# A change to a kernel

A Trainium2 kernel in raw Bass. Each change is traced through the code before it is run; then its result is given, and at the end why.

## The kernel

This version passes the check below. Parts that the changes do not touch are left out, as marked.

~~~python
from contextlib import ExitStack
import concourse.bass as bass
from concourse import mybir
ALU = mybir.AluOpType
ACT = mybir.ActivationFunctionType
F32 = mybir.dt.float32
F32R = mybir.dt.float32r
BF16 = mybir.dt.bfloat16
I32 = mybir.dt.int32
U32 = mybir.dt.uint32
AX_X = mybir.AxisListType.X
def gated_block(nc, x, ctx_in, group_prob, mask, g_xattn, g_ffn, wq, bq, wk, bk, wv, bv, wo, bo,
                ln_gamma, ln_beta, router_w, gate_up_w, down_w, sh_gate_up_w, sh_down_w, out):
    P = 128
    B, S, D = x.shape
    S2 = ctx_in.shape[1]
    KP = S2 + S2 % 2
    H, DH = 16, D // 16
    G = 4
    HG = H // G
    TPB = S // P
    NT = B * TPB
    TOK = B * S
    E, F = down_w.shape[0], down_w.shape[1]
    FS = sh_down_w.shape[0]
    FC = F // P
    TOPK = 2
    PAIRS = TOPK * NT
    SLOT_TILES = TOK * TOPK // P + E - 1
    JC = SLOT_TILES + SLOT_TILES % 2
    EPS = 1e-5
    NV = 2
    SP = 3 * P // G
    QU = 2 * P
    QSCALE = float(DH) ** -0.5
    assert D == P and FS == P and H == G * HG and HG * KP <= 512
    x_tiles, gp_tiles, mask_tiles, out_tiles = ([a[b].rearrange("(p t) d -> p t d", p=P) for b in range(B)]
                                                for a in (x, group_prob, mask, out))
    normed_dram = nc.dram_tensor("normed_rows", (TOK, D), F32, kind="Internal").ap()
    chosen_dram = nc.dram_tensor("chosen_rows", (TOPK * TOK + SLOT_TILES * P, D), F32, kind="Internal").ap()
    with ExitStack() as ctx:
        def sb(name, shape, dt=F32):
            return ctx.enter_context(nc.sbuf_tensor(name, shape, dt))
        attention = ExitStack()
        def at(name, shape, dt=F32):
            return attention.enter_context(nc.sbuf_tensor(name, shape, dt))
        def sem(name):
            return ctx.enter_context(nc.semaphore(name))
        quad = ctx.enter_context(nc.psum_tensor("banks0to3", [P, 4, 512], F32))
        bank = [quad[:, i, :] for i in range(4)] + \
            [ctx.enter_context(nc.psum_tensor(f"bank{i}", [P, 512], F32))[:] for i in range(4, 8)]
# ... lines 52 to 89 left out
        part_b = at("part_b", [SP, HG], I32)
        headsel = at("headsel", [SP, HG])
        stats = at("stats", [P, NT, 6])
        meanvar = at("meanvar", [P, NT, 2])
        veps = at("veps", [P, NT])
        rstd = at("rstd", [P, NT])
        q_stack = at("q_stack", [SP, G, TOK], F32R)
        ctxT = at("ctxT", [P, B, S2])
        k_stack = at("k_stack", [SP, G, B, HG, KP], F32R)
        v_pad = at("v_pad", [S2, B, G, HG, HG, DH])
        neg = at("neg", [P, NT, S2])
        neg_hi = at("neg_hi", [P, NT, KP], F32R)
        neg_lo = at("neg_lo", [P, NT, KP], F32R)
        bo_g = at("bo_g", [P, D])
        top = at("top", [P, 2, H])
        prob = at("prob", [P, 2, H, S2])
        probT = at("probT", [P, 2, HG, G, P])
        sums = at("sums", [P, 2, H])
        rsum = at("rsum", [P, 2, H])
        rsum_wide = at("rsum_wide", [P, 2, H, DH])
        rsumT = at("rsumT", [P, 2, P])
        attT = at("attT", [P, 2, P])
        start_up = ExitStack()
        def early(name, shape, dt=F32):
            return start_up.enter_context(nc.sbuf_tensor(name, shape, dt))
        ctx_sb = early("ctx_sb", [S2, B, D])
        wk_sb = early("wk_sb", [P, D])
        wk3 = early("wk3", [P, G, 3, P // G])
        k_full = early("k_full", [SP, G, B, S2])
        k_hi = early("k_hi", [SP, G, B, S2], F32R)
        start_up.close()
        shifted = at("shifted", [P, 2, H, S2])
        attention.close()
        stats2 = sb("stats2", [P, NT, 6])
# ... lines 124 to 175 left out
        gate = sb("gate", [P, 2, F])
        silu = sb("silu", [P, 2, F])
        hid = sb("hid", [P, 2, F])
        hidT = sb("hidT", [P, 2, F])
        y_all = sb("y_all", [P, SLOT_TILES, D])
        chosen = sb("chosen", [P, TOPK, NT, D])
        sum1 = x_sb
        shared = sb("shared", [P, TOK])
        result = z2
        def columns(e):
            return slice(e * 2 * F, (e + 1) * 2 * F)
        names = """x_in0 x_in1 ctx_in k_in v_in q_in col_in bias_in gp_in mask_in0 mask_in1 small_in sh_in gate_in
            whigh_s wlow_s down_in const iota_s headsel_s ident_s identr_s
            stats_s mv_s veps_s rstd_s z_s zT_ps zT_sb q_ps qhi_s qlo_s
            ctxT_ps ctxT_sb wq3_s wk3_s k_ps bkq_s kf_s khi_s klo_s ks_s0 ks_s1 kz_s v_ps vz_s v_s neg_s0 neg_s1 neg1_s negz_s tanh_s bog_s xb_s
            score_s max_s shift_s exp_s prob_s pt_ps pt_sb o_ps r_ps r_sb sum_s rsum_s rwide_s
            att_s y_ps x1_s st2_s mv2_s ve2_s rs2_s ve3_s rs3_s rr_s z2_s z2_out x2_ps x2_s
            log_ps dstep gap_s egap_s member_s rank_ps cnt_ps vals_s list_ps list_s expert_s
            shg_ps shc_s shsilu_s shh_s shd_ps base_s
            xg_s0 xg_s1 xg_s2 xg_s3 xgT_ps xf_s xh_s xgT_s gu_ps clip_s silu_s hid_s hT_ps hT_s yy_ps yy_s
            scat_s shared_s chosen_s00 chosen_s01 chosen_s10 chosen_s11 sum1_s result_s out_s""".split() + [f"gu_in{e}" for e in range(E)]
        s = {n: sem(n) for n in names}
        block = ctx.enter_context(nc.Block())
        HEAD, UNROLL = 4, 4
        ROUNDS = (SLOT_TILES - 2 - HEAD) // UNROLL
        assert HEAD % UNROLL == 0
        def pipeline(engine, step):
            for j in range(-2, HEAD):
                step(j, j % UNROLL, j // UNROLL)
            with engine.Fori(0, ROUNDS) as i:
                for v in range(UNROLL):
                    step(i * UNROLL + (HEAD + v), v, i + HEAD // UNROLL)
            for j in range(HEAD + UNROLL * ROUNDS, SLOT_TILES + 3):
                step(j, j % UNROLL, j // UNROLL)
        def exists(j, ahead):
            return not isinstance(j, int) or 0 <= j + ahead < SLOT_TILES
        @block.sync
        def _(sp):
# ... lines 214 to 216 left out
            for dst, v in ((bk_sb, bk), (bq_sb, bq)):
                for a in range(3):
                    with nc.allow_non_contiguous_dma(reason="a bias on the partitions of its rows"):
                        sp.dma_start(dst[32 * a:32 * a + 32, :], v.rearrange("(g r) -> r g", g=G))\
                            .then_inc(s["bias_in"], 16)
# ... lines 222 to 224 left out
            sp.dma_start(wv_sb[:], wv).then_inc(s["v_in"], 16)
            sp.dma_start(bv_sb[:], bv.rearrange("(a d) -> a d", a=1).to_broadcast([S2, D])).then_inc(s["v_in"], 16)
            sp.dma_start(gates_sb[:, 0:1], g_xattn.rearrange("(a d) -> a d", a=1).to_broadcast([P, 1]))\
                .then_inc(s["gate_in"], 16)
            sp.dma_start(gates_sb[:, 1:2], g_ffn.rearrange("(a d) -> a d", a=1).to_broadcast([P, 1]))\
                .then_inc(s["gate_in"], 16)
            sp.dma_start(bo_sb[:], bo.rearrange("(a d) -> a d", a=1).to_broadcast([P, D])).then_inc(s["gate_in"], 16)
            for b in range(B):
                sp.dma_start(gp_sb[:, b * TPB:(b + 1) * TPB, :], gp_tiles[b]).then_inc(s["gp_in"], 16)
# ... lines 234 to 260 left out
        def _(pool):
# ... lines 262 to 273 left out
            pool.tensor_copy(ident_r[:], ident[:]).then_inc(s["identr_s"], 1)
            pool.memset(k_stack[:, :, :, :, S2:KP].bitcast(F32), 0.0).then_inc(s["kz_s"], 1)
            pool.memset(v_pad[:], 0.0).then_inc(s["vz_s"], 1)
            pool.iota(part_col[:], [[0, PAIRS]], base=0, channel_multiplier=1).then_inc(s["iota_s"], 1)
# ... lines 278 to 288 left out
            pool.wait_ge(s["mask_in1"], 16)
            pool.tensor_scalar(neg[:, second], mask_sb[:, second], -1.0, 1e9, ALU.add, ALU.mult).then_inc(s["neg1_s"], 1)
            pool.wait_ge(s["neg1_s"], 1)
            pool.tensor_copy(neg_hi[:, second, 0:S2], neg[:, second]).then_inc(s["neg_s1"], 1)
            pool.wait_ge(s["neg_s1"], 1)
            pool.tensor_tensor(neg_lo[:, second, 0:S2], neg[:, second], neg_hi[:, second, 0:S2].bitcast(F32),
                               ALU.subtract).then_inc(s["neg_s1"], 1)
            pool.wait_ge(s["klo_s"], 1)
            pool.wait_ge(s["kf_s"], G)
            pool.wait_ge(s["headsel_s"], 1)
            for g in range(G):
                pool.tensor_tensor(k_stack[:, g, 1, :, 0:S2], k_full[:, g, 1:2, :].to_broadcast([SP, HG, S2]),
                                   headsel[:].rearrange("p (i a) -> p i a", a=1).to_broadcast([SP, HG, S2]),
                                   ALU.mult).then_inc(s["ks_s1"], 1)
            assert E == NT
            def weights_low(n):
                pool.wait_ge(s["whigh_s"], 2 * (n + 1))
                pool.tensor_tensor(gu_low[:, columns(n)], gu_low[:, columns(n)].bitcast(F32),
                                   gu_high[:, columns(n)].bitcast(F32), ALU.subtract).then_inc(s["wlow_s"], 1)
            pool.wait_ge(s["gp_in"], 16 * B)
            for t in range(NT):
                u = t % 2
                pool.wait_ge(s["exp_s"], t + 1)
                if t >= 2:
                    pool.wait_ge(s["pt_ps"], HG * (t - 1))
                pool.tensor_tensor(prob[:, u], shifted[:, u], gp_sb[:, t:t + 1, :].to_broadcast([P, H, S2]),
                                   ALU.mult).then_inc(s["prob_s"], 1)
                weights_low(t)
                if t == 1:
                    pool.wait_ge(s["bog_s"], 1)
                    pool.wait_ge(s["x_in0"], 16)
                    pool.wait_ge(s["x_in1"], 16)
                    pool.tensor_tensor(xb[:], x_sb[:], bo_g[:].rearrange("p (a d) -> p a d", a=1).to_broadcast([P, NT, D]),
                                       ALU.add).then_inc(s["xb_s"], 1)
            for b in range(B):
                half = slice(b * TPB, (b + 1) * TPB)
                pool.wait_ge(s["ve2_s"], b + 1)
                pool.tensor_tensor(rr[:, half], veps2[:, half], neghalf[:, half], ALU.pow).then_inc(s["rr_s"], 1)
            pool.wait_ge(s["z2_out"], 16 * B)
            pool.wait_ge(s["list_s"], 1)
            def gather(j):
                if j >= 4:
                    pool.wait_ge(s["xgT_ps"], j - 3)
                pool.indirect_dma_start(xg[:, j % 4, :], None, normed_dram,
                                        bass.IndirectOffsetOnAxis(ap=gidx[:, j:j + 1], axis=0))\
                    .then_inc(s[f"xg_s{j % 4}"], 16)
            def scatter(j):
                pool.wait_ge(s["yy_s"], j + 1)
                if j == 0:
                    pool.wait_ge(s["list_s"], 2)
                pool.indirect_dma_start(chosen_dram, bass.IndirectOffsetOnAxis(ap=sidx[:, j:j + 1], axis=0),
                                        y_all[:, j, :], None).then_inc(s["scat_s"], 16)
            LAG = 8
            for j in range(SLOT_TILES):
                gather(j)
                if j == SLOT_TILES // 2:
                    pool.wait_ge(s["shared_s"], B)
                    pool.wait_ge(s["x1_s"], NT)
                    pool.tensor_tensor(base[:], shared[:].rearrange("p (t d) -> p t d", t=NT), x1[:], ALU.add)\
                        .then_inc(s["base_s"], 1)
                if j >= LAG:
# ... lines 350 to 353 left out
        def _(act):
            act.dma_start(ctx_sb[:], ctx_in.rearrange("b k d -> k b d")).then_inc(s["ctx_in"], 16)
            act.dma_start(wk_sb[:], wk).then_inc(s["k_in"], 16)
            def evac(dst, src):
                return act.activation(dst, src, ACT.Copy)
            def thrice(dst, src):
                return act.activation(dst[:], src[:].rearrange("p (g a r) -> p g a r", g=G, a=1)
                                      .to_broadcast([P, G, 3, P // G]), ACT.Copy)
            act.wait_ge(s["k_in"], 16)
            thrice(wk3, wk_sb).then_inc(s["wk3_s"], 1)
# ... lines 364 to 373 left out
            for g in range(G):
                act.activation(k_full[:, g], bank[2 + g // 2][0:SP, (g % 2) * B * S2:(g % 2 + 1) * B * S2]
                               .rearrange("p (b k) -> p b k", b=B), ACT.Identity, bias=bkq[:, g:g + 1], scale=QSCALE)\
                    .then_inc(s["kf_s"], 1)
            def q_round(n):
                for g in range(G):
                    act.wait_ge(s["q_ps"], n * G + g + 1)
                    act.activation(q_stack[:, g, n * QU:(n + 1) * QU], bank[4 + g][0:SP, 0:QU],
                                   ACT.Identity, bias=bq_sb[:, g:g + 1]).then_inc(s["qhi_s"], 1)
            act.wait_ge(s["bias_in"], 96)
            q_round(0)
            act.wait_ge(s["gate_in"], 48)
            act.activation(tanh_g[:], gates_sb[:], ACT.Tanh).then_inc(s["tanh_s"], 1)
            def weights_high(n, half):
                act.wait_ge(s[f"gu_in{n}"], 16)
                part = slice((2 * n + half) * F, (2 * n + half + 1) * F)
                evac(gu_high[:, part], gu_low[:, part].bitcast(F32)).then_inc(s["whigh_s"], 1)
            def exp_tile(t):
                u = t % 2
                act.wait_ge(s["shift_s"], t + 1)
                act.activation(shifted[:, u], shifted[:, u], ACT.Exp).then_inc(s["exp_s"], 1)
            def back_tile(t):
                u = t % 2
                for i in range(HG):
                    act.wait_ge(s["pt_ps"], HG * t + i + 1)
                    if i == 0 and t >= 2:
                        act.wait_ge(s["o_ps"], t - 1)
                    evac(probT[0:S2, u, i], bank[4 + i % 2][0:S2, :].rearrange("p (g q) -> p g q", g=G))\
                        .then_inc(s["pt_sb"], 1)
                    if i == 1 and t + 2 < NT:
                        weights_high(t + 2, 0)
                if t + 2 < NT:
                    exp_tile(t + 2)
                    weights_high(t + 2, 1)
                act.wait_ge(s["r_ps"], t + 1)
                if t >= 2:
                    act.wait_ge(s["att_s"], t - 1)
                evac(rsumT[:, u], bank[6 + u][:, P:2 * P]).then_inc(s["r_sb"], 1)
            for t in range(NT + 2):
                if t < 3:
                    q_round(t + 1)
                if t >= 2:
                    back_tile(t - 2)
                elif t < NT:
                    exp_tile(t)
                    weights_high(t, 0)
                    weights_high(t, 1)
            act.wait_ge(s["col_in"], 32)
            for b in range(B):
                act.wait_ge(s["x2_ps"], b + 1)
                act.activation(x2T[:, b * S:(b + 1) * S], bank[b], ACT.Identity, bias=col_sb[:, 1:2],
                               scale=col_sb[:, 0:1]).then_inc(s["x2_s"], 1)
            act.wait_ge(s["gap_s"], 1)
            act.activation(egap[:], gap[:], ACT.Exp).then_inc(s["egap_s"], 1)
            for b in range(B):
                act.wait_ge(s["shc_s"], b + 1)
                act.activation(sh_silu[:, b * S:(b + 1) * S], sh_gate[:, b * S:(b + 1) * S], ACT.Silu)\
                    .then_inc(s["shsilu_s"], 1)
            def rows_high(j, u):
                act.wait_ge(s["xf_s"], j + 1)
                if not isinstance(j, int) or j > 1:
                    act.wait_ge(s["gu_ps"], (j - 1) * 2)
                evac(xgT_hi[:, u], xgT[:, u]).then_inc(s["xh_s"], 1)
            def silu_tile(j, u):
                act.wait_ge(s["clip_s"], j + 1)
                act.activation(silu[:, u], gate[:, u], ACT.Silu).then_inc(s["silu_s"], 1)
            def hidden_copy(j, u):
                act.wait_ge(s["hT_ps"], j + 1)
                evac(hidT[:, u], bank[6]).then_inc(s["hT_s"], 1)
            def y_tile(j, u):
                act.wait_ge(s["yy_ps"], j + 1)
                evac(y_all[:, bass.ds(j, 1), :].rearrange("p a d -> p (a d)"), bank[7][:, 0:D]).then_inc(s["yy_s"], 1)
            def shared_tile(b):
                act.wait_ge(s["shd_ps"], b + 1)
                act.activation(shared[:, b * S:(b + 1) * S], bank[1], ACT.Copy, scale=tanh_g[:, 1:2])\
                    .then_inc(s["shared_s"], 1)
            def act_step(j, r, n):
                if exists(j, -2):
                    hidden_copy(j - 2, r % 2)
                if exists(j, -3):
                    y_tile(j - 3, (r + 1) % 2)
                if exists(j, 0):
                    silu_tile(j, r % 2)
                if exists(j, 2):
                    rows_high(j + 2, r % 2)
                if isinstance(j, int) and j in (0, 2):
                    shared_tile(j // 2)
            pipeline(act, act_step)
        @block.tensor
        def _(pe):
# ... lines 464 to 468 left out
            def rows_transposed(b):
                pe.wait_ge(s["z_s"], TPB * (b + 1))
                for t in range(TPB):
                    m = pe.transpose(bank[b][:, t * P:(t + 1) * P], z_sb[:, b * TPB + t, :], ident[:])
                m.then_inc(s["zT_ps"], 1)
# ... lines 474 to 496 left out
            def values():
                pe.wait_ge(s["v_in"], 32)
                pe.wait_ge(s["qlo_s"], G + 1)
                pe.wait_ge(s["qhi_s"], G + 1)
                for b in range(B):
                    m = pe.matmul(bank[4][0:S2, b * D:(b + 1) * D], ctxT[:, b, :], wv_sb[:], start=True, stop=True)
                m.then_inc(s["v_ps"], 1)
            queries(0)
            def scores(t):
                b = t // TPB
                if t == 0:
                    pe.wait_ge(s["identr_s"], 1)
                    pe.wait_ge(s["negz_s"], 2)
                    pe.wait_ge(s["kz_s"], 1)
                    pe.wait_ge(s["kf_s"], G)
                    pe.wait_ge(s["zT_sb"], B)
                if t % TPB == 0:
                    pe.wait_ge(s[f"neg_s{b}"], 2)
                    pe.wait_ge(s[f"ks_s{b}"], G)
                if t * P % QU == 0:
                    pe.wait_ge(s["qlo_s"], (t * P // QU + 1) * G)
                    pe.wait_ge(s["qhi_s"], (t * P // QU + 1) * G)
                if t > 0:
                    pe.wait_ge(s["shift_s"], t)
                for g in range(G):
                    dst = bank[g][:, 0:HG * KP]
                    for n, part in enumerate((neg_hi, neg_lo)):
                        pe.matmul(dst, ident_r[:], part[:, t:t + 1, :].to_broadcast([P, HG, KP]),
                                  start=(n == 0), stop=False)
                    m = pe.matmul(dst, q_stack[:, g, t * P:(t + 1) * P],
                                  k_stack[:, g, b].rearrange("p i k -> p (i k)"), start=False, stop=True)
                m.then_inc(s["score_s"], 1)
            def attend(t):
                b, u = t // TPB, t % 2
                pe.wait_ge(s["prob_s"], t + 1)
                if t == 0:
                    pe.wait_ge(s["v_s"], B * HG)
                    pe.wait_ge(s["qlo_s"], TOK // QU * G)
                    pe.wait_ge(s["qhi_s"], TOK // QU * G)
                def turn(i):
                    k = HG * t + i
                    if k >= 2:
                        pe.wait_ge(s["pt_sb"], k - 1)
                    for g in range(G):
                        m = pe.transpose(bank[4 + i % 2][0:S2, g * P:(g + 1) * P], prob[:, u, G * g + i, :], ident[:])
                    m.then_inc(s["pt_ps"], 1)
                def weigh(i):
                    pe.wait_ge(s["pt_sb"], HG * t + i + 1)
                    if i == 0 and t >= 2:
                        pe.wait_ge(s["x1_s"], t - 1)
                    for g in range(G):
                        m = pe.matmul(bank[6 + u][32 * g:32 * g + 32, 0:P],
                                      v_pad[:, b, g, i].rearrange("p a d -> p (a d)"), probT[0:S2, u, i, g, :],
                                      start=(i == 0), stop=(i == HG - 1))
                    return m
                turn(0)
                turn(1)
                for i in range(HG):
                    m = weigh(i)
                    if i + 2 < HG:
                        turn(i + 2)
                    elif i + 2 == HG and t + 3 < NT:
                        scores(t + 3)
                m.then_inc(s["o_ps"], 1)
                pe.wait_ge(s["rwide_s"], t + 1)
                pe.transpose(bank[6 + u][:, P:2 * P], rsum_wide[:, u].rearrange("p h d -> p (h d)"), ident[:])\
                    .then_inc(s["r_ps"], 1)
            def project(t):
                pe.wait_ge(s["att_s"], t + 1)
                if t == 0:
                    pe.wait_ge(s["small_in"], 32)
                pe.matmul(bank[6 + t % 2][:, 2 * P:2 * P + D], attT[:, t % 2], wo_sb[:], start=True, stop=True).then_inc(s["y_ps"], 1)
            for n in range(3):
                scores(n)
                queries(n + 1)
                if n == 0:
                    values()
            for t in range(2, NT + 3):
# ... lines 575 to 578 left out
            def logits(b):
                pe.wait_ge(s["z2_s"], TPB * (b + 1))
                for t in range(TPB):
                    m = pe.transpose(bank[b][:, t * P:(t + 1) * P], z2[:, b * TPB + t, :], ident[:])
                m.then_inc(s["x2_ps"], 1)
                pe.wait_ge(s["x2_s"], b + 1)
                for t in range(b * TPB, (b + 1) * TPB):
                    m = pe.matmul(bank[2][:, t * E:(t + 1) * E], x2T[:, t * P:(t + 1) * P], router_sb[:],
                                  start=True, stop=True)
                m.then_inc(s["log_ps"], 1)
            def shared_up(b):
                if b == 0:
                    pe.wait_ge(s["sh_in"], 32)
                pe.matmul(bank[b], shgu_sb[:, 0:FS], x2T[:, b * S:(b + 1) * S], start=True, stop=True)
                pe.matmul(bank[4 + b], shgu_sb[:, FS:2 * FS], x2T[:, b * S:(b + 1) * S], start=True, stop=True)\
                    .then_inc(s["shg_ps"], 1)
# ... lines 595 to 601 left out
            for t in range(NT - 1):
                n = NT - 1 - t
                pe.matmul(bank[3][:, (t + 1) * E:NT * E], ones[:], member[:, t:t + 1, :].to_broadcast([P, n, E]),
                          start=(t == 0), stop=False, skip_group_check=True)
            m = pe.matmul(rank, earlier[:], member[:].rearrange("p t e -> p (t e)"), start=False, stop=True,
# ... lines 607 to 615 left out
            def shared_down(b):
                pe.wait_ge(s["shh_s"], b + 1)
                pe.wait_ge(s["shc_s"], B)
                if b > 0:
                    pe.wait_ge(s["shared_s"], b)
                for t in range(TPB):
                    m = pe.matmul(bank[1][:, t * D:(t + 1) * D], sh_hT[:, (b * TPB + t) * P:(b * TPB + t + 1) * P],
                                  shdown_sb[:], start=True, stop=True)
                m.then_inc(s["shd_ps"], 1)
            def rows_tile(j, nth, r):
                pe.wait_ge(s[f"xg_s{r}"], nth * 16)
                if not isinstance(j, int) or j > 0:
                    pe.wait_ge(s["xf_s"], j)
                pe.transpose(bank[0][:, 0:P], xg[:, r], ident[:]).then_inc(s["xgT_ps"], 1)
            def products(out, high, low, first, n):
                pe.matmul(out, high, gu_high[:, bass.ds(first, n)], start=True, stop=False)
                pe.matmul(out, high, gu_low[:, bass.ds(first, n)], start=False, stop=False)
                return pe.matmul(out, low, gu_high[:, bass.ds(first, n)], start=False, stop=True)
            def gate_up_tile(j, u):
                e = pe.value_load(exp_i[0:1, bass.ds(j, 1)], min_val=0, max_val=E - 1)
                pe.wait_ge(s["xgT_s"], j + 1)
                products(bank[2 + u], xgT_hi[:, u], xgT_lo[:, u], e * (2 * F), F).then_inc(s["gu_ps"], 1)
                products(bank[4 + u], xgT_hi[:, u], xgT_lo[:, u], e * (2 * F) + F, F).then_inc(s["gu_ps"], 1)
            def down_tile(j, u):
                e = pe.value_load(exp_i[0:1, bass.ds(j, 1)], min_val=0, max_val=E - 1)
                pe.wait_ge(s["hT_s"], j + 1)
                if not isinstance(j, int) or j > 0:
                    pe.wait_ge(s["yy_s"], j)
                for c in range(FC):
                    m = pe.matmul(bank[7][:, 0:D], hidT[:, u, c * P:(c + 1) * P],
                                  down_sb[:, bass.ds(e * (FC * D) + c * D, D)], start=(c == 0), stop=(c == FC - 1))
                m.then_inc(s["yy_ps"], 1)
            def hidden_tile(j, u):
                pe.wait_ge(s["hid_s"], j + 1)
                if not isinstance(j, int) or j > 0:
                    pe.wait_ge(s["hT_s"], j)
                for c in range(FC):
                    m = pe.transpose(bank[6][:, c * P:(c + 1) * P], hid[:, u, c * P:(c + 1) * P], ident[:])
                m.then_inc(s["hT_ps"], 1)
# ... lines 655 to 658 left out
            def pe_step(j, r, n):
                if exists(j, 2):
                    rows_tile(j + 2, n + (r + 2) // 4 + 1, (r + 2) % 4)
                if exists(j, 0):
                    gate_up_tile(j, r % 2)
                if isinstance(j, int) and j in (0, 2):
                    shared_down(j // 2)
                if exists(j, -2):
                    if isinstance(j, int) and j == 2:
                        pe.wait_ge(s["list_s"], 1)
                    down_tile(j - 2, r % 2)
# ... lines 670 to 673 left out
        def _(dve):
            steps = [0]
            def step(ins):
                steps[0] += 1
                ins.then_inc(s["dstep"], 1)
                dve.wait_ge(s["dstep"], steps[0])
            def layer_stats(b):
                dve.wait_ge(s[f"x_in{b}"], 16)
                tiles = range(b * TPB, (b + 1) * TPB)
                for t in tiles:
                    dve.bn_stats(stats[:, t, :], x_sb[:, t, :]).then_inc(s["stats_s"], 1)
                for t in tiles:
                    dve.wait_ge(s["stats_s"], t + 1)
                    dve.bn_aggr(meanvar[:, t, :], stats[:, t, :]).then_inc(s["mv_s"], 1)
                dve.wait_ge(s["mv_s"], TPB * (b + 1))
                half = slice(b * TPB, (b + 1) * TPB)
                dve.tensor_scalar(veps[:, half], meanvar[:, half, 1], EPS, None, ALU.add).then_inc(s["veps_s"], 1)
            def normalised(b):
                dve.wait_ge(s["rstd_s"], b + 1)
                for t in range(b * TPB, (b + 1) * TPB):
                    dve.tensor_scalar(z_sb[:, t, :], x_sb[:, t, :], meanvar[:, t, 0:1], rstd[:, t:t + 1],
                                      ALU.subtract, ALU.mult).then_inc(s["z_s"], 1)
            layer_stats(0)
            layer_stats(1)
            dve.memset(neg_hi[:, :, S2:KP].bitcast(F32), 0.0).then_inc(s["negz_s"], 1)
            dve.memset(neg_lo[:, :, S2:KP].bitcast(F32), 0.0).then_inc(s["negz_s"], 1)
            dve.wait_ge(s["iota_s"], 2)
            step(dve.tensor_scalar(part_b[:], part_i[:], 3, HG - 1, ALU.logical_shift_right, ALU.bitwise_and))
# ... lines 702 to 704 left out
            dve.wait_ge(s["bias_in"], 96)
            dve.tensor_scalar(bkq[:], bk_sb[:], QSCALE, None, ALU.mult).then_inc(s["bkq_s"], 1)
            dve.wait_ge(s["mask_in0"], 16)
            first = slice(0, TPB)
            step(dve.tensor_scalar(neg[:, first], mask_sb[:, first], -1.0, 1e9, ALU.add, ALU.mult))
            dve.tensor_copy(neg_hi[:, first, 0:S2], neg[:, first]).then_inc(s["neg_s0"], 1)
            dve.wait_ge(s["neg_s0"], 1)
            dve.tensor_tensor(neg_lo[:, first, 0:S2], neg[:, first], neg_hi[:, first, 0:S2].bitcast(F32), ALU.subtract)\
                .then_inc(s["neg_s0"], 1)
            dve.wait_ge(s["kf_s"], G)
            low = slice(2 * P // G, SP)
            dve.tensor_copy(k_hi[low], k_full[low]).then_inc(s["khi_s"], 1)
            dve.wait_ge(s["khi_s"], 1)
            dve.tensor_tensor(k_full[low], k_full[low], k_hi[low].bitcast(F32), ALU.subtract).then_inc(s["klo_s"], 1)
            dve.wait_ge(s["klo_s"], 1)
            dve.wait_ge(s["headsel_s"], 1)
            for g in range(G):
                dve.tensor_tensor(k_stack[:, g, 0, :, 0:S2], k_full[:, g, 0:1, :].to_broadcast([SP, HG, S2]),
                                  headsel[:].rearrange("p (i a) -> p i a", a=1).to_broadcast([SP, HG, S2]),
                                  ALU.mult).then_inc(s["ks_s0"], 1)
            def q_low(n):
                mid = slice(P // G, 2 * P // G)
                for g in range(G):
                    dve.wait_ge(s["qhi_s"], n * G + g + 1)
                    q_mid = q_stack[mid, g, n * QU:(n + 1) * QU]
                    dve.scalar_tensor_tensor(out=q_mid, in0=bank[4 + g][mid, 0:QU],
                                             scalar=bq_sb[mid, g:g + 1], in1=q_mid.bitcast(F32), op0=ALU.add,
                                             op1=ALU.subtract).then_inc(s["qlo_s"], 1)
            def values_padded():
                dve.wait_ge(s["v_ps"], 1)
                dve.wait_ge(s["v_in"], 32)
                dve.wait_ge(s["vz_s"], 1)
                for b in range(B):
                    for i in range(HG):
                        dve.tensor_tensor(
                            v_pad[:, b, :, i, i, :],
                            bank[4][0:S2, b * D:(b + 1) * D].rearrange("p (g i d) -> p g i d", g=G, i=HG)[:, :, i, :],
                            bv_sb[:].rearrange("p (g i d) -> p g i d", g=G, i=HG)[:, :, i, :], ALU.add)\
                            .then_inc(s["v_s"], 1)
            q_low(0)
            def soft_sum(t):
                u = t % 2
                dve.wait_ge(s["exp_s"], t + 1)
                dve.tensor_reduce(sums[:, u, :], shifted[:, u], AX_X, ALU.add).then_inc(s["sum_s"], 1)
                dve.wait_ge(s["sum_s"], t + 1)
                dve.reciprocal(rsum[:, u, :], sums[:, u, :]).then_inc(s["rsum_s"], 1)
                dve.wait_ge(s["rsum_s"], t + 1)
                if t >= 2:
                    dve.wait_ge(s["r_ps"], t - 1)
                dve.tensor_copy(rsum_wide[:, u], rsum[:, u, :].rearrange("p (h a) -> p h a", a=1)
                                .to_broadcast([P, H, DH])).then_inc(s["rwide_s"], 1)
            def normalise(t):
                u = t % 2
                dve.wait_ge(s["r_sb"], t + 1)
                if t >= 2:
                    dve.wait_ge(s["y_ps"], t - 1)
                dve.tensor_tensor(attT[:, u], bank[6 + u][:, 0:P], rsumT[:, u], ALU.mult).then_inc(s["att_s"], 1)
            def residual(t):
                dve.wait_ge(s["y_ps"], t + 1)
                if t == 0:
                    dve.wait_ge(s["xb_s"], 1)
                dve.scalar_tensor_tensor(out=x1[:, t, :], in0=bank[6 + t % 2][:, 2 * P:2 * P + D], scalar=tanh_g[:, 0:1], in1=xb[:, t, :],
                                         op0=ALU.mult, op1=ALU.add).then_inc(s["x1_s"], 1)
            def stats_2(t):
                dve.wait_ge(s["x1_s"], t + 1)
                dve.bn_stats(stats2[:, t, :], x1[:, t, :]).then_inc(s["st2_s"], 1)
            score_view = quad[:, :, 0:HG * KP].rearrange("p g (i k) -> p g i k", i=HG)[:, :, :, 0:S2]
            def by_group(ap):
                return ap.rearrange("p (g i) k -> p g i k", g=G)
            def variance_2(b):
                half = slice(b * TPB, (b + 1) * TPB)
                for t in range(b * TPB, (b + 1) * TPB):
                    dve.wait_ge(s["st2_s"], t + 1)
                    dve.bn_aggr(meanvar2[:, t, :], stats2[:, t, :]).then_inc(s["mv2_s"], 1)
                dve.wait_ge(s["mv2_s"], TPB * (b + 1))
                dve.tensor_scalar(veps2[:, half], meanvar2[:, half, 1], 1.0 + EPS, EPS * EPS, ALU.mult, ALU.add)\
                    .then_inc(s["ve2_s"], 1)
            def normalised_2(b):
                dve.wait_ge(s["rr_s"], b + 1)
                for t in range(b * TPB, (b + 1) * TPB):
                    dve.tensor_scalar(z2[:, t, :], x1[:, t, :], meanvar2[:, t, 0:1], rr[:, t:t + 1],
                                      ALU.subtract, ALU.mult).then_inc(s["z2_s"], 1)
            for t in range(NT + 4):
                u = t % 2
                if t < NT:
                    if t == 2:
                        q_low(3)
                    dve.wait_ge(s["score_s"], t + 1)
                    dve.tensor_reduce(top[:, u, :].rearrange("p (g i) -> p g i", g=G), score_view, AX_X, ALU.max)\
                        .then_inc(s["max_s"], 1)
                if t >= 4:
                    residual(t - 4)
                if t >= 5:
                    stats_2(t - 5)
                if t < NT:
                    if t == 0:
                        dve.wait_ge(s["ks_s1"], G)
                    dve.wait_ge(s["max_s"], t + 1)
                    if t >= 2:
                        dve.wait_ge(s["prob_s"], t - 1)
                        dve.wait_ge(s["sum_s"], t - 1)
                    dve.tensor_tensor(by_group(shifted[:, u]), score_view,
                                      by_group(top[:, u, :].rearrange("p (h a) -> p h a", a=1).to_broadcast([P, H, S2])),
                                      ALU.subtract).then_inc(s["shift_s"], 1)
                if t < 2:
                    q_low(t + 1)
                if t == 0:
                    values_padded()
                    dve.wait_ge(s["tanh_s"], 1)
                    dve.wait_ge(s["gate_in"], 48)
                    dve.tensor_scalar(bo_g[:], bo_sb[:], tanh_g[:, 0:1], None, ALU.mult).then_inc(s["bog_s"], 1)
                if 3 <= t < NT + 3:
                    normalise(t - 3)
                if 1 <= t < NT + 1:
                    soft_sum(t - 1)
                if t == NT:
                    dve.wait_ge(s["iota_s"], 5)
                    dve.tensor_copy(iota_f[:], iota_i[:])
                    dve.tensor_copy(iota_b[:], iota_i[:])
# ... lines 824 to 838 left out
            for t in range(NT):
                m = dve.max_index(best_i[:, t, :], best[:, t, :], logit[:, t, :])
            dve.tensor_tensor(gap[:], best[:, :, 1], best[:, :, 0], ALU.subtract).then_inc(s["gap_s"], 1)
            step(m)
            step(dve.tensor_copy(choice_f[:], best_i[:, :, 0:TOPK].rearrange("p t k -> p k t")))
            for k in range(TOPK):
                m = dve.tensor_tensor(onehot[:, k], iota_f[:, 0:E].rearrange("p (a e) -> p a e", a=1)
                                      .to_broadcast([P, NT, E]),
                                      choice_f[:, k, :].rearrange("p (t a) -> p t a", a=1).to_broadcast([P, NT, E]),
                                      ALU.is_equal)
            step(m)
            dve.tensor_tensor(member[:], onehot[:, 0], onehot[:, 1], ALU.add).then_inc(s["member_s"], 1)
            def shared_clip(b):
                dve.wait_ge(s["shg_ps"], b + 1)
                dve.tensor_scalar(sh_gate[:, b * S:(b + 1) * S], bank[b], -10.0, 10.0, ALU.max, ALU.min)\
                    .then_inc(s["shc_s"], 1)
            dve.wait_ge(s["cnt_ps"], 1)
            step(dve.tensor_scalar(cnt_i[:], bank[6][:, 0:E], float(P - 1), None, ALU.add))
            step(dve.tensor_scalar(tiles_i[:], cnt_i[:], 7, None, ALU.logical_shift_right))
            step(dve.tensor_copy(tiles_f[:], tiles_i[:]))
            dve.wait_ge(s["const"], 7)
            step(dve.tensor_tensor(tiles_sq[:], upto[:], tiles_f[:].rearrange("p (a e) -> p a e", a=1)
                                   .to_broadcast([P, E, E]), ALU.mult))
            step(dve.tensor_reduce(tiles_incl[:], tiles_sq[:], AX_X, ALU.add))
            step(dve.tensor_tensor(tiles_excl[:], tiles_incl[:], tiles_f[:], ALU.subtract))
            step(dve.tensor_scalar(start[:], tiles_excl[:], float(P), None, ALU.mult))
            dve.wait_ge(s["rank_ps"], 1)
            step(dve.tensor_tensor(slot_te[:], bank[3][:, 0:NT * E].rearrange("p (t e) -> p t e", t=NT),
                                   start[:].rearrange("p (a e) -> p a e", a=1).to_broadcast([P, NT, E]), ALU.add))
            for k in range(TOPK):
                m = dve.tensor_tensor(slot_sel[:, k], onehot[:, k], slot_te[:], ALU.mult)
            step(m)
            step(dve.tensor_reduce(slot_f[:], slot_sel[:].rearrange("p k t e -> p (k t) e"), AX_X, ALU.add))
            step(dve.tensor_copy(slot_i[:], slot_f[:]))
            dve.tensor_scalar(sj_i[:], slot_i[:], 7, None, ALU.logical_shift_right)
            step(dve.tensor_scalar(sr_i[:], slot_i[:], P - 1, None, ALU.bitwise_and))
            dve.tensor_copy(sj_b[:], sj_i[:])
            step(dve.tensor_copy(sr_b[:], sr_i[:]))
            dve.tensor_tensor(hot_j[:], iota_b[:, 0:JC].rearrange("p (a j) -> p a j", a=1).to_broadcast([P, PAIRS, JC]),
                              sj_b[:].rearrange("p (n a) -> p n a", a=1).to_broadcast([P, PAIRS, JC]), ALU.is_equal)
            step(dve.tensor_tensor(hot_r[:], iota_b[:].rearrange("p (a r) -> p a r", a=1).to_broadcast([P, PAIRS, P]),
                                   sr_b[:].rearrange("p (n a) -> p n a", a=1).to_broadcast([P, PAIRS, P]), ALU.is_equal))
            dve.tensor_tensor(hot_v[:], hot_j[:].rearrange("p n (a j) -> p n a j", a=1).to_broadcast([P, PAIRS, NV, JC]),
                              vals[:].rearrange("p n (v a) -> p n v a", a=1).to_broadcast([P, PAIRS, NV, JC]), ALU.mult)\
                .then_inc(s["vals_s"], 1)
            shared_clip(0)
            dve.wait_ge(s["list_ps"], 1)
            step(dve.tensor_copy(lists[:], bank[7][:, 0:NV * JC].rearrange("p (v j) -> p v j", v=NV)))
            step(dve.tensor_tensor(row_li[:], lists[:, 0, :], lists[:, 1, :], ALU.add))
            dve.tensor_scalar(gidx[:], row_li[:], TOK - 1, None, ALU.bitwise_and).then_inc(s["list_s"], 1)
            step(dve.scalar_tensor_tensor(out=unused[:], in0=lists[:, 1, :], scalar=0.0, in1=dump_f[:],
                                          op0=ALU.is_equal, op1=ALU.mult))
            dve.scalar_tensor_tensor(out=sidx[:], in0=row_li[:], scalar=-float(TOPK * TOK), in1=unused[:],
                                     op0=ALU.add, op1=ALU.add).then_inc(s["list_s"], 1)
            shared_clip(1)
            step(dve.tensor_tensor(past[:], tiles_incl[:].rearrange("p (a e) -> p a e", a=1).to_broadcast([P, JC, E]),
                                   iota_f[:, 0:JC].rearrange("p (j a) -> p j a", a=1).to_broadcast([P, JC, E]),
                                   ALU.is_le))
            step(dve.tensor_reduce(exp_f[:], past[:], AX_X, ALU.add))
            step(dve.tensor_scalar(exp_c[:], exp_f[:], float(E - 1), None, ALU.min))
            dve.tensor_copy(exp_i[:], exp_c[:]).then_inc(s["expert_s"], 1)
            for b in range(B):
                c = slice(b * S, (b + 1) * S)
                dve.wait_ge(s["shsilu_s"], b + 1)
                dve.tensor_tensor(sh_hT[:, c], bank[4 + b], sh_silu[:, c], ALU.mult).then_inc(s["shh_s"], 1)
            def rows_full(j, u):
                dve.wait_ge(s["xgT_ps"], j + 1)
                dve.tensor_scalar(xgT[:, u], bank[0][:, 0:P], col_sb[:, 0:1], col_sb[:, 1:2], ALU.mult, ALU.add)\
                    .then_inc(s["xf_s"], 1)
            def rows_low(j, u):
                dve.wait_ge(s["xf_s"], j + 1)
                dve.wait_ge(s["xh_s"], j + 1)
                dve.tensor_tensor(xgT_lo[:, u], xgT[:, u], xgT_hi[:, u].bitcast(F32), ALU.subtract)\
                    .then_inc(s["xgT_s"], 1)
            def clip_tile(j, u):
                dve.wait_ge(s["gu_ps"], j * 2 + 1)
                dve.tensor_scalar(gate[:, u], bank[2 + u], -10.0, 10.0, ALU.max, ALU.min).then_inc(s["clip_s"], 1)
            def hid_tile(j, u):
                dve.wait_ge(s["silu_s"], j + 1)
                dve.wait_ge(s["gu_ps"], j * 2 + 2)
                dve.tensor_tensor(hid[:, u], bank[4 + u], silu[:, u], ALU.mult).then_inc(s["hid_s"], 1)
            def dve_step(j, r, n):
                if exists(j, 0):
# ... lines 922 to 937 left out
            for b in range(B):
                dve.wait_ge(s[f"chosen_s{b}0"], 16)
                for t in range(b * TPB, (b + 1) * TPB):
                    dve.scalar_tensor_tensor(out=sum1[:, t, :], in0=chosen[:, 0, t, :], scalar=wgt_g[:, 0, t:t + 1],
                                             in1=base[:, t, :], op0=ALU.mult, op1=ALU.add).then_inc(s["sum1_s"], 1)
                dve.wait_ge(s[f"chosen_s{b}1"], 16)
                for t in range(b * TPB, (b + 1) * TPB):
                    dve.wait_ge(s["sum1_s"], t + 1)
                    dve.scalar_tensor_tensor(out=result[:, t, :], in0=chosen[:, 1, t, :], scalar=wgt_g[:, 1, t:t + 1],
                                             in1=sum1[:, t, :], op0=ALU.mult, op1=ALU.add).then_inc(s["result_s"], 1)
_INS = ['x', 'ctx_1024', 'fside_BxSxS2_0', 'mask_BxSxS2_ik1', 'g_xattn', 'g_ffn', 'L0_xattn_wq_k', 'L0_xattn_wq_b',
        'L0_xattn_wk_k', 'L0_xattn_wk_b', 'L0_xattn_wv_k', 'L0_xattn_wv_b', 'L0_xattn_wo_k', 'L0_xattn_wo_b',
        'L0_ffn_ln_gamma', 'L0_ffn_ln_beta', 'L0_ffn_router_w', 'L0_ffn_gate_up_w', 'L0_ffn_down_w',
        'L0_ffn_shared_gate_up_w', 'L0_ffn_shared_down_w']
def kernel(**inputs):
# ... lines 953 to 958 left out
    for name in _INS:
        a = _np.ascontiguousarray(inputs[name])
        arrays[f"in_{name}_dram"] = a
        args.append(nc.dram_tensor(f"in_{name}_dram", a.shape, _mybir.dt.from_np(a.dtype), kind="ExternalInput").ap())
    shape = inputs["x"].shape
    args.append(nc.dram_tensor("out_0_dram", shape, _mybir.dt.float32, kind="ExternalOutput").ap())
# ... lines 965 to 968 left out
~~~

## The check

Each version is built for the chip and then run in the instruction-level simulator with its race detector on. The run must end, and the outputs must be finite and agree with the reference within bounds. A version can fail by a data race, a semaphore race, a deadlock, NaN or inf, wrong values, a read of memory that it has not written, or a refusal by the build. The simulator fills memory that was never written with NaN and refuses most reads of bytes that still belong to an earlier tile. The race detector takes semaphore waits and drains, with what follows from them, as order. Queue order serves between TensorE's matmuls and transposes, except in the row-tile case below; on another engine it does not order a compute instruction's write after an earlier compute instruction's read, whatever the distance. It also counts as data races, when nothing orders them, two engines on one PSUM bank and 32-partition quadrant, reads included; two matmuls from different row tiles of one tiling mode into one bank and quadrant; and two Pool instructions in which different Q7 cores both read or both write the same 16 partitions, the cores being counted from each operand's start partition. A wait on an engine's compute instruction covers its earlier compute instructions. Most reads of SBUF or PSUM bytes last written under another tensor's name are refused, padding included.

## Change 1, to the kernel above

~~~diff
--- before.py
+++ after.py
@@ -18,6 +18,7 @@
     H, DH = 16, D // 16
     G = 4
     HG = H // G
+    DVE_HEADS = H - HG
     TPB = S // P
     NT = B * TPB
     TOK = B * S
@@ -102,6 +103,7 @@
         neg_lo = at("neg_lo", [P, NT, KP], F32R)
         bo_g = at("bo_g", [P, D])
         top = at("top", [P, 2, H])
+        neg_top = at("neg_top", [P, 2, HG])
         prob = at("prob", [P, 2, H, S2])
         probT = at("probT", [P, 2, HG, G, P])
         sums = at("sums", [P, 2, H])
@@ -188,7 +190,7 @@
             whigh_s wlow_s down_in const iota_s headsel_s ident_s identr_s
             stats_s mv_s veps_s rstd_s z_s zT_ps zT_sb q_ps qhi_s qlo_s
             ctxT_ps ctxT_sb wq3_s wk3_s k_ps bkq_s kf_s khi_s klo_s ks_s0 ks_s1 kz_s v_ps vz_s v_s neg_s0 neg_s1 neg1_s negz_s tanh_s bog_s xb_s
-            score_s max_s shift_s exp_s prob_s pt_ps pt_sb o_ps r_ps r_sb sum_s rsum_s rwide_s
+            score_s max_s negtop_s expg_s shift_s exp_s prob_s pt_ps pt_sb o_ps r_ps r_sb sum_s rsum_s rwide_s
             att_s y_ps x1_s st2_s mv2_s ve2_s rs2_s ve3_s rs3_s rr_s z2_s z2_out x2_ps x2_s
             log_ps dstep gap_s egap_s member_s rank_ps cnt_ps vals_s list_ps list_s expert_s
             shg_ps shc_s shsilu_s shh_s shd_ps base_s
@@ -311,6 +313,7 @@
                 pool.wait_ge(s["exp_s"], t + 1)
                 if t >= 2:
                     pool.wait_ge(s["pt_ps"], HG * (t - 1))
+                pool.wait_ge(s["expg_s"], t + 1)
                 pool.tensor_tensor(prob[:, u], shifted[:, u], gp_sb[:, t:t + 1, :].to_broadcast([P, H, S2]),
                                    ALU.mult).then_inc(s["prob_s"], 1)
                 weights_low(t)
@@ -391,7 +394,18 @@
             def exp_tile(t):
                 u = t % 2
                 act.wait_ge(s["shift_s"], t + 1)
-                act.activation(shifted[:, u], shifted[:, u], ACT.Exp).then_inc(s["exp_s"], 1)
+                act.activation(shifted[:, u, 0:DVE_HEADS], shifted[:, u, 0:DVE_HEADS], ACT.Exp).then_inc(s["exp_s"], 1)
+            def exp_group(t):
+                u = t % 2
+                act.wait_ge(s["negtop_s"], t + 1)
+                if t >= 2:
+                    act.wait_ge(s["prob_s"], t - 1)
+                    act.wait_ge(s["rsum_s"], t - 1)
+                for i in range(HG):
+                    h = DVE_HEADS + i
+                    m = act.activation(shifted[:, u, h, :], bank[3][:, i * KP:i * KP + S2], ACT.Exp,
+                                       bias=neg_top[:, u, i:i + 1], accum_out=sums[:, u, h:h + 1])
+                m.then_inc(s["expg_s"], 1)
             def back_tile(t):
                 u = t % 2
                 for i in range(HG):
@@ -401,9 +415,10 @@
                     evac(probT[0:S2, u, i], bank[4 + i % 2][0:S2, :].rearrange("p (g q) -> p g q", g=G))\
                         .then_inc(s["pt_sb"], 1)
                     if i == 1 and t + 2 < NT:
-                        weights_high(t + 2, 0)
+                        exp_group(t + 2)
                 if t + 2 < NT:
                     exp_tile(t + 2)
+                    weights_high(t + 2, 0)
                     weights_high(t + 2, 1)
                 act.wait_ge(s["r_ps"], t + 1)
                 if t >= 2:
@@ -415,6 +430,7 @@
                 if t >= 2:
                     back_tile(t - 2)
                 elif t < NT:
+                    exp_group(t)
                     exp_tile(t)
                     weights_high(t, 0)
                     weights_high(t, 1)
@@ -518,6 +534,7 @@
                     pe.wait_ge(s["qhi_s"], (t * P // QU + 1) * G)
                 if t > 0:
                     pe.wait_ge(s["shift_s"], t)
+                    pe.wait_ge(s["expg_s"], t)
                 for g in range(G):
                     dst = bank[g][:, 0:HG * KP]
                     for n, part in enumerate((neg_hi, neg_lo)):
@@ -552,11 +569,11 @@
                 turn(0)
                 turn(1)
                 for i in range(HG):
+                    if i + 2 == HG and t + 3 < NT:
+                        scores(t + 3)
                     m = weigh(i)
                     if i + 2 < HG:
                         turn(i + 2)
-                    elif i + 2 == HG and t + 3 < NT:
-                        scores(t + 3)
                 m.then_inc(s["o_ps"], 1)
                 pe.wait_ge(s["rwide_s"], t + 1)
                 pe.transpose(bank[6 + u][:, P:2 * P], rsum_wide[:, u].rearrange("p h d -> p (h d)"), ident[:])\
@@ -745,8 +762,10 @@
             def soft_sum(t):
                 u = t % 2
                 dve.wait_ge(s["exp_s"], t + 1)
-                dve.tensor_reduce(sums[:, u, :], shifted[:, u], AX_X, ALU.add).then_inc(s["sum_s"], 1)
+                dve.tensor_reduce(sums[:, u, 0:DVE_HEADS], shifted[:, u, 0:DVE_HEADS], AX_X, ALU.add)\
+                    .then_inc(s["sum_s"], 1)
                 dve.wait_ge(s["sum_s"], t + 1)
+                dve.wait_ge(s["expg_s"], t + 1)
                 dve.reciprocal(rsum[:, u, :], sums[:, u, :]).then_inc(s["rsum_s"], 1)
                 dve.wait_ge(s["rsum_s"], t + 1)
                 if t >= 2:
@@ -770,7 +789,7 @@
                 dve.bn_stats(stats2[:, t, :], x1[:, t, :]).then_inc(s["st2_s"], 1)
             score_view = quad[:, :, 0:HG * KP].rearrange("p g (i k) -> p g i k", i=HG)[:, :, :, 0:S2]
             def by_group(ap):
-                return ap.rearrange("p (g i) k -> p g i k", g=G)
+                return ap.rearrange("p (g i) k -> p g i k", i=HG)
             def variance_2(b):
                 half = slice(b * TPB, (b + 1) * TPB)
                 for t in range(b * TPB, (b + 1) * TPB):
@@ -792,6 +811,9 @@
                     dve.wait_ge(s["score_s"], t + 1)
                     dve.tensor_reduce(top[:, u, :].rearrange("p (g i) -> p g i", g=G), score_view, AX_X, ALU.max)\
                         .then_inc(s["max_s"], 1)
+                    dve.wait_ge(s["max_s"], t + 1)
+                    dve.tensor_scalar(neg_top[:, u, :], top[:, u, DVE_HEADS:H], -1.0, None, ALU.mult)\
+                        .then_inc(s["negtop_s"], 1)
                 if t >= 4:
                     residual(t - 4)
                 if t >= 5:
@@ -799,13 +821,13 @@
                 if t < NT:
                     if t == 0:
                         dve.wait_ge(s["ks_s1"], G)
-                    dve.wait_ge(s["max_s"], t + 1)
                     if t >= 2:
                         dve.wait_ge(s["prob_s"], t - 1)
                         dve.wait_ge(s["sum_s"], t - 1)
-                    dve.tensor_tensor(by_group(shifted[:, u]), score_view,
-                                      by_group(top[:, u, :].rearrange("p (h a) -> p h a", a=1).to_broadcast([P, H, S2])),
-                                      ALU.subtract).then_inc(s["shift_s"], 1)
+                    dve.tensor_tensor(by_group(shifted[:, u, 0:DVE_HEADS]), score_view[:, 0:G - 1],
+                                      by_group(top[:, u, 0:DVE_HEADS].rearrange("p (h a) -> p h a", a=1)
+                                               .to_broadcast([P, DVE_HEADS, S2])), ALU.subtract)\
+                        .then_inc(s["shift_s"], 1)
                 if t < 2:
                     q_low(t + 1)
                 if t == 0:
~~~

### Trace

**Step 1. The diff, hunk by hunk.**
- `DVE_HEADS = H - HG` is 16 - 4 = 12.
- `neg_top` is a new SBUF tensor [P, 2, HG], 32 bytes per partition, in the attention stack after `top`.
- Semaphores `negtop_s` and `expg_s` are new.
- Pool: `prob` also waits on `expg_s`.
- ACT: `exp_tile` shrinks to heads 0..11. New `exp_group` reads `bank[3]`, writes heads 12..15 of `shifted` and `sums`, and takes `neg_top` as bias.
- ACT: `back_tile` runs `exp_group(t + 2)` at i == 1, and `weights_high(t + 2, 0)` moves later. The prologue runs `exp_group(t)` before `exp_tile(t)`.
- PE: `scores` also waits on `expg_s`; `scores(t + 3)` moves before `weigh(2)`.
- DVE: `soft_sum` reduces 12 heads and waits on `expg_s` before the reciprocal.
- DVE: `by_group` splits by `i=HG`. The `max_s` wait moves up, `neg_top` is made, and the subtraction covers banks 0..2 and heads 0..11.

**Step 2. Shapes and operands.** `by_group` on 12 heads with i=4 gives 3 groups, matching `score_view[:, 0:G - 1]`. Head `DVE_HEADS + i` is group 3, column block `i * KP` of bank 3, which agrees with the `(g i)` order of `top`. ScalarE may read PSUM and write SBUF; a per-partition bias and an accumulator output are operands the Trainium skill's ScalarE page gives to ACTIVATE. Value: exp(score - top), as before. Shapes fit.

**Step 3. Does bank 3 get two engines at once?** In trip 0 DVE reduces banks 0..3 (`max_s` 1), waits `max_s` >= 1, and makes `neg_top` (`negtop_s` 1). ACT waits `negtop_s` >= 1 and reads bank 3, while the DVE subtraction reads banks 0..2 only. PE's `scores(1)` waits `shift_s` >= 1 and `expg_s` >= 1 before rewriting. In trip 7, `scores(7)` waits for 7 of both. The later bank 3 rank matmuls follow `attend(7)`, whose `prob_s` >= 8 lies behind Pool's `expg_s` >= 8. Bank 3 is ordered by `pe.wait_ge(s["expg_s"], t)` and that chain.

**Step 4. Is `neg_top` or `top` overwritten early?** At trip 2 slot 0 returns. DVE waits `score_s` >= 3; PE issued `scores(2)` after `expg_s` >= 2, which covers both earlier `exp_group` calls, and after `shift_s` >= 2. Both old readers are finished.

**Step 5. `sums` and the recurring use of `shifted`.** `exp_group(2)` waits `prob_s` >= 1, so Pool has read slot 0, and `rsum_s` >= 1, so the reciprocal has read `sums`. DVE's reduce now touches heads 0..11 only. `soft_sum` waits `expg_s` before the reciprocal. For t >= 2 these are covered by the two waits under `if t >= 2:`.

**Step 6. Can the moved `scores(t + 3)` deadlock?** HG is 4, so it comes at i = 2, after turns 0..3 and weighs 0 and 1. For t = 0 it waits `shift_s` 3 and `expg_s` 3. `exp_group(2)` on ACT comes after the second evacuation, which needs `pt_ps` 2, already issued. It needs `negtop_s` 3 from `scores(2)`, `prob_s` 1, and `rsum_s` 1 from DVE trip 1. `shift_s` 3 needs `prob_s` 1 and `sum_s` 1. For t = 4 it needs `expg_s` 7, that is `exp_group(6)` in `back_tile(4)`, with `prob_s` 5 and `rsum_s` 5; none of these stands behind `weigh(2)` of tile 4. At t = 5 no `scores` call remains. Pool's `weights_low(t)` needs the halves from `back_tile(t - 2)`, which come earlier. No cycle appears in the printed lines; lines 575 to 578, which order `attend` and `project`, are left out.

**Step 7. The first trips of `exp_group`: who held those bytes before?** For t = 0 and 1 no wait beyond `negtop_s` is taken. `shifted` is allocated right after `start_up.close()`, so it lies over `ctx_sb`, `wk_sb`, `wk3`, `k_full` and `k_hi`.

Bytes from that base: `ctx_sb` 2 * 128 * 4 = 1024, `wk_sb` 512, and `wk3` 4 * 3 * 32 * 4 = 1536, so `k_full` starts at 3072 and is 4 * 2 * S2 * 4 = 32 * S2 long. Slot 0 of `shifted` is 64 * S2 long; its heads 12..15 lie at 48 * S2 to 64 * S2. These meet `k_full` when 64 * S2 > 3072 and 48 * S2 < 3072 + 32 * S2, that is for S2 from 49 to 191. S2 is not printed, but `HG * KP <= 512` limits KP to 128. At S2 = 64 the ranges are 3072..4096 against 3072..5120; at S2 = 128 they are 6144..8192 against 3072..7168.

**Step 8. Does anything order that write after the last reader of `k_full`?** Pool reads `k_full[:, g, 1:2, :]` in the four products that increment `ks_s1`. The DVE subtraction waits for them: `if t == 0: dve.wait_ge(s["ks_s1"], G)`. That wait now follows the `neg_top` instruction that increments `negtop_s`, so ACT can be released before it.

Could ACT inherit the order from PE? `negtop_s` 1 follows `score_s` 1. `scores(0)` waits `identr_s`, `negz_s`, `kz_s`, `kf_s`, `zT_sb`, and, with b = 0, `neg_s0` and `ks_s0`, plus the query semaphores. `identr_s` and `kz_s` come from early Pool instructions, before the `ks_s1` products; `ks_s0` is DVE's own. `ks_s1` is waited on by PE only at t = 4. ACT's earlier printed waits, up to `exp_group(0)`, concern loads, queries and `negtop_s`, none of them from Pool.

So ACT's `shifted[:, 0, 12..15, :]` write and Pool's `k_full` read have no order between them. Pool also waits for `mask_in1` and runs three mask operations first, so it may well be late. The existing DVE wait is the protection this overlay needed, and the new writer bypasses it.

**Step 9. Remaining places.** Semaphore names total about 133 with the eight `gu_in`, below the 256 on the core, of which some are reserved. Each new semaphore is raised by one engine in order. `neg_top` moves the later attention tensors by 32 bytes; their full overlay cannot be laid out because lines 124 to 175 are left out.

**Step 10. Weighing.** The steady state, bank 3 and the deadlock question hold on the printed lines. The fault is met in the first trip: ACT writes new `shifted` bytes over `k_full` with no path from `ks_s1`. For S2 between 49 and 128 it is unordered on every schedule. A late Pool read could also meet bytes under another name or wrong data, but the unordered pair is the cause. The forecast is a data race between Pool and ACT in SBUF; an S2 of 48 or less would be the main way to escape.

Verdict before the run: it fails with a data race (chance of passing: 9 in 100).

### Result

The version failed with a data race.

~~~text
RaceCondition: Single-core race (core 0)
WRITE(shifted) without proper synchronization with prior op READ(k_full) which is Pool instruction #28, but this WRITE is only synchronized with Pool instructions through #14.
Prior Instruction I-143 :  PL TensorTensor out=[dt.float32r@k_stack_set+936:[[2496, 96], [78, 4], [1, 77]]] in=[dt.float32@k_full_set+231:[[616, 96], [0, 4], [1, 77]], dt.float32@headsel_set:[[4, 96], [1, 4], [0, 77]]] op=AluOpType.mult  update:S[ks_s1]++1
Current Instruction I-427 : ACT Activation wait:S[negtop_s]>=1 out=[dt.float32@shifted_set+924:[[2464, 128], [1, 77]], dt.float32@sums_set+12:[[32, 128], [1, 1]]] in=[dt.float32@banks0to3_set+1536:[[2048, 128], [1, 77]], dt.float32@neg_top_set:[[8, 128], [1, 1]], 1, 0] func=ActivationFunctionType.Exp 
~~~

## Trying a fix

Steps 7 and 8 found it. With `S2` = 77, Pool's I-143 is the `g` = 1 `ks_s1` product on `k_full`; ACT's I-427 writes `shifted` head 12 (+924 elements). Moving the `ks_s1` wait before `negtop_s` orders both ACT and the subtraction.

~~~diff
--- before.py
+++ after.py
@@ -813,4 +813,6 @@
                         .then_inc(s["max_s"], 1)
                     dve.wait_ge(s["max_s"], t + 1)
+                    if t == 0:
+                        dve.wait_ge(s["ks_s1"], G)
                     dve.tensor_scalar(neg_top[:, u, :], top[:, u, DVE_HEADS:H], -1.0, None, ALU.mult)\
                         .then_inc(s["negtop_s"], 1)
@@ -820,6 +822,4 @@
                     stats_2(t - 5)
                 if t < NT:
-                    if t == 0:
-                        dve.wait_ge(s["ks_s1"], G)
                     if t >= 2:
                         dve.wait_ge(s["prob_s"], t - 1)
~~~

`negtop_s` 1 now follows all four `ks_s1` increments, so ACT's first overlay write follows Pool's reads. Pool's products need earlier DVE results and no `exp_group`, so no cycle is added. Slot 1 heads 12..15 start at byte 8624, beyond `k_hi`, which ends at 8000. The remaining risk is an overlay in the left-out allocations, moved by the 32 bytes of `neg_top`, or an order in lines 575 to 578; both weigh less than the closed path. Chance of passing: 84 in 100.

The patched version passed the check.

The run confirms that the moved `ks_s1` wait closes the race and that no other fault shows in the simulator. It does not prove the left-out lines right, and the patched version was not run on a chip. The patch cures the fault and keeps the whole change. It gives up one overlap: the first `neg_top` now waits for Pool. A wait in `exp_group` itself would hold only ACT.

## Why change 1 failed

The rule comes from the check: when one engine writes bytes that another still reads, semaphore waits or drains, with what follows from them, must put the read first. Before the change DVE's subtraction was the first writer of `shifted`. It stood behind `dve.wait_ge(s["ks_s1"], G)`, and ACT followed through `shift_s`.

A chip can be harmed too: the Trainium skill's architecture page says engines run in parallel unless semaphores order them, so a late Pool would read exponentials into `k_stack`. Not run.

The trace in hindsight. Step 8 decided it: the new writer bypasses the `ks_s1` wait.

Step 10 is false in "For S2 between 49 and 128 it is unordered on every schedule". Pool reads batch 1 only, from 3072 + 4 * S2, and slot 0 ends at 64 * S2, so those bytes meet only from S2 = 52; "an S2 of 48 or less" should likewise be 51. Step 7's 49 concerns the whole of `k_full` and stands.

The result settles the doubt over S2: it is 77. Step 3's claim that the rank matmuls follow `attend(7)`, and step 6's order of `attend` and `project`, rest on left-out lines; the run of the patched version found no race or deadlock there in the simulator.

To carry over. When a change gives a tensor laid over closed buffers a new first writer, trace the order that holds for that writer back to the last uses of each old buffer; a wait placed before the former first writer may now come too late.
